# A change to a kernel

A Trainium2 kernel in raw Bass. Each change is traced through the code before it is run; then its result is given, and at the end why.

## The inputs

From the reference program:

~~~python
kernel_name = 'mk_decoder_preln_d2_seqx_r8_749c0c'
~~~

The reference program's inputs, by name, type and shape:

~~~text
x: float32 [4, 256, 256]
ctx_2048: float32 [4, 256, 256]
mask_BxS2_ik0: int32 [4, 256]
L0_attn_Wq: float32 [256, 32, 64]
L0_attn_bq: float32 [32, 64]
L0_attn_Wk: float32 [256, 8, 64]
L0_attn_bk: float32 [8, 64]
L0_attn_Wv: float32 [256, 8, 64]
L0_attn_bv: float32 [8, 64]
L0_attn_Wo: float32 [32, 64, 256]
L0_attn_bo: float32 [256]
L0_attn_sinks: float32 [32]
L0_xattn_Wq: float32 [256, 256]
L0_xattn_bq: float32 [256]
L0_xattn_Wk: float32 [256, 256]
L0_xattn_bk: float32 [256]
L0_xattn_Wv: float32 [256, 256]
L0_xattn_bv: float32 [256]
L0_xattn_Wo: float32 [256, 256]
L0_xattn_bo: float32 [256]
L0_xattn_ln_gamma: float32 [256]
L0_xattn_ln_beta: float32 [256]
L0_xattn_residual_scale: float32 []
L0_ffn_router_weight: float32 [8, 256]
L0_ffn_gate_up_proj: float32 [8, 352, 256]
L0_ffn_down_proj: float32 [8, 256, 176]
L0_ffn_sh_gate_w: float32 [704, 256]
L0_ffn_sh_up_w: float32 [704, 256]
L0_ffn_sh_down_w: float32 [256, 704]
L0_ffn_shared_gate_w: float32 [1, 256]
L1_attn_wq: float32 [2048, 256]
L1_attn_bq: float32 [2048]
L1_attn_wk: float32 [2048, 256]
L1_attn_bk: float32 [2048]
L1_attn_wv: float32 [2048, 256]
L1_attn_bv: float32 [2048]
L1_attn_wo: float32 [256, 2048]
L1_attn_bo: float32 [256]
L1_attn_ln_g: float32 [256]
L1_attn_ln_b: float32 [256]
L1_xattn_Wh: float32 [2, 128, 128]
L1_xattn_wg_w: float32 [256, 256]
L1_xattn_wo_w: float32 [256, 256]
L1_xattn_gn_gamma: float32 [256]
L1_xattn_gn_beta: float32 [256]
L1_ffn_W_q: float32 [256, 128]
L1_ffn_keys: float32 [2, 64, 64]
L1_ffn_down_embed: float32 [512, 256]
L1_ffn_up_embed: float32 [512, 256]
L1_ffn_gate_w: float32 [256, 1024]
L1_ffn_up_w: float32 [256, 1024]
L1_ffn_down_w: float32 [1024, 256]
~~~

## The kernel

This version passes the check below. Parts that the changes do not touch are left out, as marked.

~~~python
from contextlib import ExitStack
import numpy as np
import concourse.bass as bass
import concourse.mybir as mybir
from concourse.alu_op_type import AluOpType as ALU
F32 = mybir.dt.float32
F32R = mybir.dt.float32r
BF16 = mybir.dt.bfloat16
U32 = mybir.dt.uint32
ACT = mybir.ActivationFunctionType
AX = mybir.AxisListType
P = 128
B, S, D = 4, 256, 256
T = B * S
NT = T // P
KD = D // P
NC = 512
NH2 = T // NC
# ... lines 19 to 47 left out
class Kernel:
# ... lines 49 to 51 left out
        self.xn = self.sb(ctx, "xn", [P, NT, D])
# ... lines 53 to 66 left out
    def fetch(self, eng, src, *groups):
        for group in groups:
            for name, shape, _ in AHEAD[group]:
                tile = self.tile[name]
                where = src[name] if name in src else src[name[:-1]][int(name[-1])]
                eng.dma_start(tile[tuple([slice(None)] * len(shape))], where).then_inc(self.arrived[group], 16)
    def wait(self, eng, group):
        eng.wait_ge(self.arrived[group], 16 * len(AHEAD[group]))
    def sb(self, ctx, name, shape, dt=F32):
        return ctx.enter_context(self.nc.sbuf_tensor("sb_" + name, shape, dt))
    def ps(self, ctx, name, n=NC):
        return ctx.enter_context(self.nc.psum_tensor(name, [P, n], F32))
    def sem(self, name):
        s = self.nc.alloc_semaphore(name=name)
        self.sems.append(s)
        return s
# ... lines 83 to 95 left out
def split_product(nc, out, a, b, start, stop, **kw):
    for i, (p, q) in enumerate(((1, 0), (0, 1), (0, 0))):
        ins = nc.tensor.matmul(out, a[p], b[q], start=start and i == 0, stop=stop and i == 2, **kw)
    return ins
HALF = NT // 2
def row_stats(nc, dve, k, src, done, turn, half):
    tiles = range(half * HALF, (half + 1) * HALF)
    for t in tiles:
        nc.vector.bn_stats(k.stats[:, t, :], src[:, t, :]).then_inc(done, 1)
    dve.wait_ge(done, (turn * 2 + half) * 2 * HALF + HALF)
    for t in tiles:
        nc.vector.bn_aggr(k.mv[:, t, :], k.stats[:, t, :]).then_inc(done, 1)
def root_ready(turn, half):
    return 1 + 2 * (turn * 2 + half + 1)
def row_scale(nc, dve, k, src, dst, rstd_ready, turn, half, out_sem):
    dve.wait_ge(rstd_ready, root_ready(turn, half))
    for t in range(half * HALF, (half + 1) * HALF):
        nc.vector.tensor_scalar(dst[:, t, :], src[:, t, :], k.mv[:, t, 0:1], k.rstd[:, t:t + 1],
                                ALU.subtract, ALU.mult).then_inc(out_sem, 1)
def row_scale_by(nc, dve, k, src, by, plus, mid, dst, done, rstd_ready, turn, half, mid_sem, count, out_sem):
    tiles = range(half * HALF, (half + 1) * HALF)
    dve.wait_ge(done, (turn * 2 + half + 1) * 2 * HALF)
    for t in tiles:
        nc.vector.scalar_tensor_tensor(out=mid[:, t, :], in0=src[:, t, :], scalar=k.mv[:, t, 0:1], in1=by(t),
                                       op0=ALU.subtract, op1=ALU.mult).then_inc(mid_sem, 1)
    dve.wait_ge(rstd_ready, root_ready(turn, half))
    for n, t in enumerate(tiles):
        dve.wait_ge(mid_sem, count + n + 1)
        nc.vector.scalar_tensor_tensor(out=dst[:, t, :], in0=mid[:, t, :], scalar=k.rstd[:, t:t + 1], in1=plus(t),
                                       op0=ALU.mult, op1=ALU.add).then_inc(out_sem, 1)
def norm_rows(nc, dve, k, src, dst, done, rstd_ready, turn, out_sem):
    for half in range(2):
        row_stats(nc, dve, k, src, done, turn, half)
    for half in range(2):
# ... lines 130 to 132 left out
def inverse_root(nc, pool, k, done, rstd_ready, turn, eps=LN_EPS, halves=range(2)):
    for half in halves:
        cols = slice(half * HALF, (half + 1) * HALF)
        pool.wait_ge(done, (turn * 2 + half + 1) * 2 * HALF)
        nc.gpsimd.tensor_scalar(k.ve[:, cols], k.mv[:, cols, 1], eps, None, ALU.add).then_inc(rstd_ready, 1)
        pool.wait_ge(rstd_ready, root_ready(turn, half) - 1)
        nc.gpsimd.tensor_tensor(k.rstd[:, cols], k.ve[:, cols], k.minus_half[:, cols], ALU.pow).then_inc(rstd_ready, 1)
# ... lines 140 to 148 left out
def attention_0(nc, k, src):
    with ExitStack() as ctx:
        sb = lambda name, shape, dt=F32: k.sb(ctx, "a0_" + name, shape, dt)
# ... lines 152 to 154 left out
        parts = lambda name, shape: [sb(f"{name}_{part}", shape, F32R) for part in ("high", "low")]
# ... lines 156 to 160 left out
        qT = [[sb(f"qT{i}{j}", [P, T]) for j in range(A0_PAIRS)] for i in range(2)]
# ... lines 162 to 176 left out
        pp = k.ps(ctx, "a0_pp")
        pS = [k.ps(ctx, f"a0_pS{i}") for i in range(2)]
# ... lines 179 to 184 left out
        sem = lambda name: k.sem("a0_" + name)
# ... lines 186 to 189 left out
        scored, maxed, probs, turnedP, PT_ready = (sem("scored"), sem("maxed"), sem("probs"),
# ... lines 191 to 236 left out
        def _(pool):
# ... lines 238 to 240 left out
            def project(G, par, c):
                pool.wait_ge(roped, G * 6 + c + 1)
                if c < 4:
                    half = c % 2
                    nc.gpsimd.tensor_tensor(qT[par][c // 2][:, half * NC:(half + 1) * NC],
                                            t1[c % 2][:, :, :].rearrange("p b s -> p (b s)"),
                                            t2[c % 2][:, :, :].rearrange("p b s -> p (b s)"),
                                            ALU.add).then_inc(chunk, 1)
                else:
                    half = c - 4
                    pool.wait_ge(chunk, G * NCH + c)
                    nc.gpsimd.tensor_tensor(kr[:, :, :], t1[c % 2][:, :, :], t2[c % 2][:, :, :],
                                            ALU.add).then_inc(kr_done, 1)
# ... lines 254 to 259 left out
            def low(counter, n, whole, part, done):
                pool.wait_ge(counter, n)
                nc.gpsimd.tensor_tensor(part[1][:, :], whole, part[0][:, :], ALU.subtract).then_inc(done, 1)
# ... lines 263 to 278 left out
        def _(act):
# ... lines 280 to 292 left out
            for j in (0, 2, 1, 3):
                act.wait_ge(turned, (j % NH2) + 1)
                high_of(nc, part_of(k.xs[0], j), turn_banks[j][:, :]).then_inc(x_high, 1)
            def exps(G, par, u):
                U = G * A0_U + u
# ... lines 298 to 300 left out
                for h in range(2):
                    out = nc.scalar.activation(Pm[u % 4][:, h, :], nS[u % 2][:, h, :], ACT.Exp,
                                               bias=nm[(u // 2) % 4][:, 2 * (u % 2) + h:2 * (u % 2) + h + 1],
                                               scale=-1.0)
                out.then_inc(probs, 1)
            def evac_PT(G, u):
                U = G * A0_U + u
# ... lines 308 to 335 left out
        def _(dve):
# ... lines 337 to 345 left out
            for t in range(NT):
                nc.vector.tensor_tensor(k.x[:, t, :], k.x[:, t, :], bo[:, :], ALU.add).then_inc(bo_in, 1)
            dve.wait_ge(bo_in, NT)
            def rope(G, par, c):
                n = c % 2
                bias = w[par][:, A0_W - A0_NB + c // 2:A0_W - A0_NB + c // 2 + 1]
# ... lines 352 to 362 left out
                nc.vector.scalar_tensor_tensor(out=t2[n][hi, :, :], in0=a[lo], scalar=bias[lo],
                                               in1=cs(sinq, lo), op0=ALU.add, op1=ALU.mult).then_inc(roped, 1)
            def values(t):
                dve.wait_ge(valued, t + 1)
                nc.vector.tensor_tensor(v[:, :, t, 0:A0_D], v_banks[t % 4][:, :].rearrange("p (g n) -> p g n", g=A0_G),
                                        bv[:, :].rearrange("p (g n) -> p g n", g=A0_G), ALU.add).then_inc(v_ready, 1)
            def sinks(G, par):
# ... lines 370 to 372 left out
                nc.vector.tensor_scalar(nsink[par][:, :], w[par][:, sink:sink + A0_R], -1.0, None,
                                        ALU.mult).then_inc(ns_ready, 1)
            def maxima(G, par, u):
                U, j = G * A0_U + u, u // 2
                k.wait(dve, "a0")
                dve.wait_ge(scored, U + 1)
# ... lines 379 to 395 left out
            def outputs(G, j):
# ... lines 397 to 399 left out
                nc.vector.tensor_tensor(den[:, 0, :], o[:, :, A0_D], es[j % 4][:, :], ALU.add).then_inc(den_ready, 1)
# ... lines 401 to 405 left out
                nc.vector.tensor_tensor(O[j % 2][:, :, :], o[:, :, 0:A0_D],
                                        den[:, 1, :].rearrange("p (h o) -> p h o", o=1).to_broadcast([P, A0_R, A0_D]),
                                        ALU.mult).then_inc(O_ready, 1)
            def add_y(G, j):
# ... lines 410 to 412 left out
                nc.vector.tensor_tensor(k.x[:, j, :], pY[:, 0:D], k.x[:, j, :], ALU.add).then_inc(added, 1)
# ... lines 414 to 447 left out
        def _(pe):
            k.wait(pe, "ident")
            turn_rows(nc, pe, k, turn_banks, xn_ready, 0, turned)
            def chunk_of(G, par, c):
# ... lines 452 to 457 left out
                for d in range(KD):
                    off = (d * A0_PAIRS * P + col) if c < 4 else (A0_NQ + d * P)
                    out = split_product(nc, pp[:, :], [g[:, off:off + P] for g in ws[par]],
                                        [x[:, d, half * NC:(half + 1) * NC] for x in k.xs],
                                        start=(d == 0), stop=(d == KD - 1))
                out.then_inc(proj, 1)
            def values_of(t):
                if t >= 4:
                    pe.wait_ge(v_ready, t - 3)
                for d in range(KD):
                    out = split_product(nc, v_banks[t % 4][:, :], [x[:, d, t * P:(t + 1) * P] for x in k.xs],
                                        [g[:, d * NC:(d + 1) * NC] for g in wvs],
                                        start=(d == 0), stop=(d == KD - 1))
                out.then_inc(valued, 1)
            def scores(G, par, u):
                U, b, qt, pair = G * A0_U + u, u // 4, (u // 2) % 2, u % 2
# ... lines 474 to 477 left out
                c = b * S + qt * P
                nc.tensor.matmul(pS[u % 2][:, :], qT[par][pair][:, c:c + P],
                                 kz[par][:, b, :, :].rearrange("p h s -> p (h s)"),
                                 start=True, stop=True).then_inc(scored, 1)
            def values_at(G, t):
                return v[:, G, t, :] if isinstance(G, int) else v[:, bass.ds(G, 1), t, :].rearrange("p g n -> p (g n)")
            def turn_P(G, u):
                U = G * A0_U + u
# ... lines 486 to 513 left out
            def project_out(G, par, j):
# ... lines 515 to 519 left out
                for c in range(2):
                    out = split_product(nc, pY[:, 0:D], [g[:, c * P:(c + 1) * P] for g in OT[j % 2]],
# ... lines 522 to 554 left out
def norm_and_turn(nc, k, ctx, tag, banks, eps=LN_EPS, split=False, whole=True):
    sem = lambda name: k.sem(f"{tag}_{name}")
    ln, rstd_ready, xn_ready, turned, xT_ready = (sem("ln"), sem("rstd_ready"), sem("xn_ready"),
                                                  sem("turned"), sem("xT_ready"))
    def on_vector(dve):
        norm_rows(nc, dve, k, k.x, k.xn, ln, rstd_ready, 0, xn_ready)
# ... lines 561 to 568 left out
    def part(tile, j):
        return tile[:, j // NH2, (j % NH2) * NC:(j % NH2 + 1) * NC]
    BY_HALF = (0, 2, 1, 3)
    def on_scalar(act):
        for j in BY_HALF:
            act.wait_ge(turned, (j % NH2) + 1)
            if whole:
                nc.scalar.copy(part(k.xT, j), banks[j][:, :]).then_inc(xT_ready, 1)
            if split:
                high_of(nc, part(k.xs[0], j), banks[j][:, :]).then_inc(high_ready, 1)
    def lows_on_vector(dve):
        for i, j in enumerate(BY_HALF):
            dve.wait_ge(high_ready, i + 1)
            low_of(nc, part(k.xs[1], j), part(k.xT, j) if whole else banks[j][:, :], part(k.xs[0], j))\
                .then_inc(low_ready, 1)
    if split:
        return on_vector, on_gpsimd, on_tensor, on_scalar, lows_on_vector, low_ready
    return on_vector, on_gpsimd, on_tensor, on_scalar, (ln, rstd_ready, xn_ready, xT_ready)
X0_H, X0_D = 16, 16
X0_HM = P // X0_D
X0_U = 2 * X0_H // 2
X0_CLIP = 50.0
def cross_attention_0(nc, k, src):
    with ExitStack() as ctx:
        sb = lambda name, shape, dt=F32: k.sb(ctx, "x0_" + name, shape, dt)
        w = k.tile["x0_w"]
        cT = k.tile["ctxT"]
        cols = k.tile["x0_cols"]
        rows = k.tile["x0_rows"]
# ... lines 598 to 613 stand in the diff
        pOT = k.ps(ctx, "x0_pOT")
        pY = [k.ps(ctx, f"x0_pY{i}") for i in range(2)]
        sem = lambda name: k.sem("x0_" + name)
        on_vector, on_gpsimd, on_tensor, on_scalar, (ln, rstd_ready, xn_ready, xT_ready) = \
# ... lines 618 to 623 stand in the diff
        rec_ready, O_ready, turnedO, OT_ready = sem("rec_ready"), sem("O_ready"), sem("turnedO"), sem("OT_ready")
        projected, shaped, scaled, dn, summed = (sem("projected"), sem("shaped"), sem("scaled"), sem("dn"),
                                                 sem("summed"))
        block = ctx.enter_context(nc.Block())
# ... lines 628 to 648 stand in the diff
            k.wait(act, "x0")
# ... lines 650 to 665 stand in the diff
                if U < B * X0_U:
                    kt = u % 2
                    act.wait_ge(clip_done, U + 1)
                    if U == 0:
                        act.wait_ge(consts, 3)
                    if U >= 6:
                        act.wait_ge(weighed, (U - 6) // 2 + 1)
                    nc.scalar.activation(PT[U % 6][:, :, :], clipped[U % 2][:, :, :], ACT.Exp,
                                         scale=keep[:, 2 * b + kt:2 * b + kt + 1],
                                         bias=drop[:, 2 * b + kt:2 * b + kt + 1]).then_inc(probs, 1)
                    if u == 4 and b + 1 < B:
                        queries_out(b + 1)
                for qt in range(2):
                    r = U - X0_U - 8 - qt
                    if r >= 0 and r % X0_U == 0:
                        j = 2 * (r // X0_U) + qt
                        act.wait_ge(turnedO, j + 1)
                        nc.scalar.copy(OT[qt][:, :, :].rearrange("p c q -> p (c q)"), pOT[:, 0:2 * P])\
                            .then_inc(OT_ready, 1)
        @block.vector
# ... lines 686 to 691 stand in the diff
            nc.vector.tensor_scalar(drop[:, :], keep[:, :], 1.0, X0_CLIP, ALU.subtract, ALU.mult).then_inc(consts, 1)
            dve.wait_ge(xn_ready, NT)
            for t in range(NT):
                nc.vector.tensor_tensor(k.x[:, t, :], k.x[:, t, :], rows[:, 3, :], ALU.add).then_inc(shaped, 1)
            def normalise(b, qt):
                j = 2 * b + qt
                dve.wait_ge(weighed, X0_H // 2 * (b + 1))
                o = pO[qt][:, 0:X0_H * (X0_D + 1)].rearrange("p (h n) -> p h n", h=X0_H)
                nc.vector.reciprocal(rec[:, qt, :], o[:, :, X0_D]).then_inc(rec_ready, 1)
                dve.wait_ge(rec_ready, j + 1)
                if b >= 1:
                    dve.wait_ge(turnedO, j - 1)
                nc.vector.tensor_tensor(O[qt][:, :, :], o[:, :, 0:X0_D],
                                        rec[:, qt, :].rearrange("p (h o) -> p h o", o=1).to_broadcast([P, X0_H, X0_D]),
                                        ALU.mult).then_inc(O_ready, 1)
            def scale_delta(b, qt):
                j = 2 * b + qt
                dve.wait_ge(projected, j + 1)
                nc.vector.tensor_tensor(delta[:, j, :], pY[qt][:, 0:D], rows[:, 1, :],
                                        ALU.add).then_inc(scaled, 1)
                dve.wait_ge(scaled, 2 * j + 1)
                nc.vector.tensor_scalar(delta[:, j, :], delta[:, j, :], rs[:, 0:1], None, ALU.mult)\
                    .then_inc(scaled, 1)
            def add_normed(half):
                dve.wait_ge(scaled, (half + 1) * NT)
                row_stats(nc, dve, k, delta, ln, 1, half)
                if half == 0:
                    dve.wait_ge(shaped, NT)
# ... lines 720 to 733 stand in the diff
                        dve.wait_ge(probs, U - 1)
                    nc.vector.tensor_scalar(clipped[U % 2][:, :, :].rearrange("p h s -> p (h s)"), pS[U % 2][:, :],
                                            X0_CLIP, -X0_CLIP, ALU.min, ALU.max).then_inc(clip_done, 1)
                for qt in range(2):
                    r = U - X0_U - 3
                    if r >= 0 and r % X0_U == 0:
                        normalise(r // X0_U, qt)
# ... lines 741 to 748 stand in the diff
            k.wait(pe, "x0")
            k.wait(pe, "ctx")
            for m in range(KD):
                for half in range(NH2):
                    for d in range(KD):
                        out = nc.tensor.matmul(front[2 * m + half][:, :], w[:, 1, d, m * P:(m + 1) * P],
                                               cT[:, d, half * NC:(half + 1) * NC], start=(d == 0), stop=(d == KD - 1))
                    out.then_inc(keyed, 1)
            for t in range(NT):
                for d in range(KD):
                    out = nc.tensor.matmul(back[t // 2][:, (t % 2) * D:(t % 2 + 1) * D], cT[:, d, t * P:(t + 1) * P],
                                           w[:, 2, d, :], start=(d == 0), stop=(d == KD - 1))
                if t % 2 == 1:
                    out.then_inc(valued, 1)
            pe.wait_ge(k_out, 4)
            on_tensor(pe)
            def project_queries(b):
# ... lines 766 to 772 stand in the diff
                                               k.xT[:, d, b * S:(b + 1) * S], start=(d == 0), stop=(d == KD - 1))
                out.then_inc(proj, 1)
# ... lines 775 to 787 stand in the diff
                if n == 0:
                    pe.wait_ge(v_out, NT)
                    pe.wait_ge(ones_set, 1)
                if pair == 0:
                    if b >= 1:
                        pe.wait_ge(O_ready, 2 * b)
                for h in range(2):
                    c0 = (2 * pair + h) * (X0_D + 1)
                    for qt in range(2):
                        for kt in range(2):
                            out = nc.tensor.matmul(pO[qt][:, c0:c0 + X0_D + 1],
                                                   PT[(2 * n + kt) % 6][:, h, qt * P:(qt + 1) * P],
                                                   v[:, 2 * b + kt, 2 * pair + h, :], start=(kt == 0), stop=(kt == 1))
                out.then_inc(weighed, 1)
            def turn_O(b, qt):
                j = 2 * b + qt
                pe.wait_ge(O_ready, j + 1)
                if j >= 1:
                    pe.wait_ge(OT_ready, j)
                for c in range(KD):
                    out = nc.tensor.transpose(pOT[:, c * P:(c + 1) * P],
                                              O[qt][:, c * X0_HM:(c + 1) * X0_HM, :].rearrange("p h n -> p (h n)"),
                                              k.tile["ident"][:, :])
                out.then_inc(turnedO, 1)
            def project_out(b, qt):
                j = 2 * b + qt
                pe.wait_ge(OT_ready, j + 1)
                if b >= 1:
                    pe.wait_ge(scaled, 2 * (j - 2) + 1)
                for c in range(KD):
                    out = nc.tensor.matmul(pY[qt][:, 0:D], OT[qt][:, c, :], w[:, 3, c, :],
# ... lines 819 to 821 left out
            for U in range(B * X0_U + 12):
                b, u = U // X0_U, U % X0_U
                if U < B * X0_U:
                    scores(U)
                    if u == 4 and b + 1 < B:
                        project_queries(b + 1)
                if U % 2 == 0 and 0 <= (U - 4) // 2 < B * X0_H // 2 and U >= 4:
                    weigh((U - 4) // 2)
                for qt in range(2):
                    r = U - X0_U - 8 - qt
                    if r >= 0 and r % X0_U == 0:
                        turn_O(r // X0_U, qt)
                    r = U - X0_U - 9 - qt
                    if r >= 0 and r % X0_U == 0:
                        project_out(r // X0_U, qt)
# ... lines 837 to 843 left out
def experts_0(nc, k, src):
    with ExitStack() as ctx:
        sb = lambda name, shape, dt=F32: k.sb(ctx, "m0_" + name, shape, dt)
# ... lines 847 to 856 left out
        combT = sb("combT", [M0_COLS, T])
        zeros = sb("zeros", [P, NC], BF16)
        gu = [k.tile[f"m0_gu{i}"] for i in range(2)]
        dn = [k.tile[f"m0_dn{i}"] for i in range(2)]
        cw = [sb(f"cw{i}", [P, T]) for i in range(2)]
        parts = lambda name, shape: [sb(f"{name}_{part}", shape, F32R) for part in ("high", "low")]
        gus = [parts(f"gu{i}", [P, 2 * D]) for i in range(2)]
        dns = [parts(f"dn{i}", [P, D]) for i in range(2)]
        sg = [sb(f"sg{i}", [P, NC]) for i in range(2)]
        hu = [sb(f"hu{h}", [P, NC]) for h in range(2)]
        hT = [sb(f"hT{h}", [P, NC]) for h in range(2)]
        hs = [parts(f"h{i}", [P, T]) for i in range(2)]
# ... lines 869 to 871 left out
        table = nc.dram_tensor("m0_table", (M0_COLS, M0_PER, T), F32, kind="Internal").ap()
        sem = lambda name: k.sem("m0_" + name)
# ... lines 874 to 889 left out
        def tiles(eng, step):
            step(0, 0)
            step(1, 1)
            with eng.Fori(0, PAIRS) as i:
# ... lines 894 to 901 left out
        def _(sp):
            sp.wait_ge(combT_ready, 2)
            spread_rows = combT[:, :].rearrange("e (o t) -> e o t", o=1).to_broadcast([M0_COLS, M0_PER, T])
# ... lines 905 to 918 left out
            def per_granule(rows, n):
                g = rows[bass.ds(n * (P // M0_GRAN), P // M0_GRAN)]
                return g.rearrange("(g o) t -> g o t", o=1).to_broadcast([P // M0_GRAN, M0_GRAN, T])
# ... lines 922 to 932 left out
        def _(act):
# ... lines 934 to 951 left out
            for h in range(2):
                act.wait_ge(turnedC, 1)
                nc.scalar.copy(combT[:, h * NC:(h + 1) * NC], acc[1 + h][0:M0_COLS, :]).then_inc(combT_ready, 1)
            def step(n, par):
# ... lines 956 to 963 left out
                for h in range(2):
                    act.wait_ge(h_ready, 2 * n + h + 1)
                    high_of(nc, hs[par][0][:, h * NC:(h + 1) * NC], hT[h][:, :]).then_inc(h_high, 1)
            tiles(act, step)
        @block.vector
        def _(dve):
# ... lines 970 to 995 left out
            nc.vector.tensor_scalar(gap[:, :, 1:2], lg[:, :, M0_E:M0_E + 1], -1.0, None, ALU.mult).then_inc(gates, 1)
# ... lines 997 to 1003 left out
            nc.vector.tensor_scalar(eg[:, :, :], eg[:, :, :], 1.0, None, ALU.add).then_inc(comb_ready, 1)
# ... lines 1005 to 1007 left out
            nc.vector.tensor_scalar(eg[:, :, 0:1], eg[:, :, 0:1], 1.0, None, ALU.subtract).then_inc(comb_ready, 1)
            dve.wait_ge(comb_ready, 6)
            nc.vector.tensor_tensor(share[:, :, 2:3], eg[:, :, 0:1], share[:, :, 0:1], ALU.mult).then_inc(comb_ready, 1)
# ... lines 1011 to 1018 left out
            nc.vector.tensor_tensor(comb[:, :, 0:M0_E], hot[:, :, 0, :], hot[:, :, 1, :], ALU.add).then_inc(comb_ready, 1)
            def times_up(n, par):
                for h in range(2):
# ... lines 1022 to 1024 left out
                    nc.vector.tensor_tensor(hu[h][:, :], sg[h][:, :], pu[h][:, :], ALU.mult).then_inc(up_done, 1)
            def times_combine(n, par):
                dve.wait_ge(cw_in[par], arrivals(n, par, 0))
                for h in range(2):
# ... lines 1029 to 1031 left out
                    nc.vector.tensor_tensor(hT[h][:, :], hu[h][:, :], cw[par][:, h * NC:(h + 1) * NC],
                                            ALU.mult).then_inc(h_ready, 1)
# ... lines 1034 to 1042 left out
            for a in range(4):
                nc.vector.tensor_tensor(k.x[:, 2 * a:2 * a + 2, :], acc[a][:, :].rearrange("p (t n) -> p t n", t=2),
                                        k.x[:, 2 * a:2 * a + 2, :], ALU.add).then_inc(added, 1)
# ... lines 1046 to 1105 left out
def attention_1(nc, k, src):
    with ExitStack() as ctx:
        sb = lambda name, shape, dt=F32: k.sb(ctx, "a1_" + name, shape, dt)
# ... lines 1109 to 1111 left out
        parts = lambda name, shape: [sb(f"{name}_{part}", shape, F32R) for part in ("high", "low")]
# ... lines 1113 to 1118 left out
        qT = [sb(f"qT{i}", [P, T]) for i in range(2)]
        kT = [sb(f"kT{i}", [P, T]) for i in range(2)]
# ... lines 1121 to 1131 left out
        pp = [k.ps(ctx, f"a1_pp{i}") for i in range(2)]
        pS = [k.ps(ctx, f"a1_pS{i}") for i in range(2)]
# ... lines 1134 to 1138 left out
        sem = lambda name: k.sem("a1_" + name)
# ... lines 1140 to 1148 left out
        scored, maxed, probs, turnedP, PT_ready = (sem("scored"), sem("maxed"), sem("probs"),
# ... lines 1150 to 1169 left out
        def arrived(eng, H, par, sems):
            if not isinstance(H, int):
                eng.wait_ge(sems[par], (H + (2 - par)) * 8 - 16)
            elif H >= 2:
                eng.wait_ge(sems[par], 16 * (H // 2))
# ... lines 1175 to 1195 left out
        def _(pool):
# ... lines 1197 to 1200 left out
            def low(counter, n, whole, part, done, by=1):
                pool.wait_ge(counter, n)
                nc.gpsimd.tensor_tensor(part[1][:, :], whole, part[0][:, :], ALU.subtract).then_inc(done, by)
            def w_low(X, par):
                low(w_high, X + 1, w[par][:, 0:2 * KD * P], ws[par], w_split)
            def project(X, par):
                for c in range(4):
                    pool.wait_ge(roped, X * 4 + (c + 1))
                    dst, half = (qT, kT)[c // 2][par], c % 2
                    nc.gpsimd.tensor_tensor(dst[:, half * NC:(half + 1) * NC],
                                            t1[c % 2][:, :, :].rearrange("p b s -> p (b s)"),
                                            t2[c % 2][:, :, :].rearrange("p b s -> p (b s)"),
                                            ALU.add).then_inc(chunk, 1)
# ... lines 1214 to 1228 left out
        def _(act):
# ... lines 1230 to 1243 left out
            for j in (0, 2, 1, 3):
                act.wait_ge(turned, (j % NH2) + 1)
                high_of(nc, part_of(k.xs[0], j), turn_banks[j][:, :]).then_inc(x_high, 1)
            def values(X, c):
# ... lines 1248 to 1251 left out
                nc.scalar.copy(v[:, :, 2 * n:2 * n + 2, 0:P],
                               pp[c % 2][:, :].rearrange("p (t h n) -> p h t n", t=2, h=2)).then_inc(v_ready, 1)
            def swap(X, par, c):
# ... lines 1255 to 1258 left out
                bias = w[par][:, A1_W - 2 + kind:A1_W - 1 + kind]
                lo, hi = slice(0, 64), slice(64, 128)
                for a, b in ((lo, hi), (hi, lo)):
                    out = nc.scalar.activation(t2[n][a, :, :].rearrange("p b s -> p (b s)"), pp[n][b, :], ACT.Identity,
                                               bias=bias[b])
                out.then_inc(swapped, 1)
            def step(H, par, first=False, last=False, drain=False):
# ... lines 1266 to 1273 left out
                for b in range(A1_U if not drain else 2):
# ... lines 1275 to 1280 left out
                    if not drain:
                        act.wait_ge(maxed, H * A1_U + (b + 1))
                        nc.scalar.activation(Pm[b % 2][:, 0:P], nS[b % 2][:, 0:P], ACT.Exp,
                                             bias=nm[b % 2][:, 0:1], scale=-1.0)
                        nc.scalar.activation(Pm[b % 2][:, P:3 * P], nS[b % 2][:, P:3 * P], ACT.Exp,
                                             bias=nm[b % 2][:, 1:2], scale=-1.0).then_inc(probs, 1)
# ... lines 1287 to 1301 left out
        def _(dve):
# ... lines 1303 to 1315 left out
            def base_tile(t):
                nc.vector.tensor_tensor(k.x[:, t, :], k.x[:, t, :], rows[:, 2, :], ALU.add).then_inc(based, 1)
                dve.wait_ge(based, NT + 2 * t + 1)
                nc.vector.tensor_tensor(k.x[:, t, :], k.x[:, t, :], hn[:, t, :], ALU.add).then_inc(based, 1)
            def rope(X, par, c):
                n, kind = c % 2, c // 2
                bias = w[par][:, A1_W - 2 + kind:A1_W - 1 + kind]
# ... lines 1323 to 1326 left out
                nc.vector.tensor_tensor(t2[n][:, :, :], t2[n][:, :, :], table(1), ALU.mult).then_inc(roped, 1)
            def maxima(H, b):
                dve.wait_ge(scored, H * A1_U + (b + 1))
# ... lines 1330 to 1334 left out
                nc.vector.tensor_tensor_reduce(nS[b % 2][:, P:3 * P], pS[b % 2][:, P:3 * P], cmask[:, P:3 * P], -1.0,
                                               3.0e38, ALU.add, ALU.min, nm[b % 2][:, 1:2]).then_inc(maxed, 1)
# ... lines 1337 to 1350 left out
            def add_y(H, u):
# ... lines 1352 to 1354 left out
                nc.vector.tensor_tensor(k.x[:, 2 * u:2 * u + 2, :], pY[:, :].rearrange("p (c n) -> p c n", c=2),
                                        k.x[:, 2 * u:2 * u + 2, :], ALU.add).then_inc(added, 1)
# ... lines 1357 to 1387 left out
        def _(pe):
# ... lines 1389 to 1415 left out
            def scores(H, par, b):
# ... lines 1417 to 1422 left out
                nc.tensor.matmul(pS[b % 2][:, P:3 * P], qT[par][:, c + P:c + S], kT[par][:, c:c + S],
                                 start=True, stop=True).then_inc(scored, 1)
# ... lines 1425 to 1488 left out
def retention_1(nc, k, src):
    with ExitStack() as ctx:
        sb = lambda name, shape, dt=F32: k.sb(ctx, "x1_" + name, shape, dt)
# ... lines 1492 to 1504 left out
        sem = lambda name: k.sem("x1_" + name)
# ... lines 1506 to 1508 left out
        scored, raw_ready, A_ready, weighed, O_ready = (sem("scored"), sem("raw_ready"), sem("A_ready"),
# ... lines 1510 to 1520 left out
        def _(act):
# ... lines 1522 to 1539 left out
            for h in range(X1_H):
                for st in range(2):
                    act.wait_ge(weighed, 2 * h + st + 1)
                    nc.scalar.copy(O[:, st:NT:2, h * P:(h + 1) * P],
                                   ba[2 * h + st][:, :].rearrange("p (b n) -> p b n", b=B)).then_inc(O_ready, 1)
            for j in (0, 2, 1, 3):
                act.wait_ge(turned, (j % NH2) + 1)
                nc.scalar.copy(k.xT[:, j // NH2, (j % NH2) * NC:(j % NH2 + 1) * NC], bb[j][:, :]).then_inc(mT_ready, 1)
        @block.vector
        def _(dve):
            on_vector(dve)
            k.wait(dve, "x1")
            for h in range(X1_H):
                dve.wait_ge(scored, h + 1)
                nc.vector.tensor_tensor(raw[:, h, :], bb[h][:, 0:3 * P], decay[:, h, :], ALU.mult).then_inc(raw_ready, 1)
                dve.wait_ge(raw_ready, 2 * h + 1)
                nc.vector.scalar_tensor_tensor(out=A[:, h, 0:3 * P], in0=raw[:, h, :], scalar=-1.0, in1=raw[:, h, :],
                                               op0=ALU.mult, op1=ALU.max).then_inc(raw_ready, 1)
# ... lines 1558 to 1560 left out
            for t in range(NT):
                nc.vector.tensor_tensor(Wg[:, t, :], W[:, t, :], rows[:, 0, :], ALU.mult).then_inc(shaped, 1)
                nc.vector.tensor_tensor(Wb[:, t, :], W[:, t, :], rows[:, 1, :], ALU.mult).then_inc(shaped, 1)
# ... lines 1564 to 1570 left out
            for g in range(4):
                dve.wait_ge(projected, g + 1)
                nc.vector.tensor_tensor(k.x[:, 2 * g:2 * g + 2, :], ba[g][:, :].rearrange("p (t n) -> p t n", t=2),
                                        k.x[:, 2 * g:2 * g + 2, :], ALU.add).then_inc(added, 1)
            dve.wait_ge(added, 4)
        @block.tensor
        def _(pe):
# ... lines 1578 to 1612 left out
            for h in range(X1_H):
# ... lines 1614 to 1619 left out
                out.then_inc(scored, 1)
# ... lines 1621 to 1644 left out
def memory_1(nc, k, src):
    with ExitStack() as ctx:
        sb = lambda name, shape, dt=F32: k.sb(ctx, "f1_" + name, shape, dt)
# ... lines 1648 to 1673 left out
        parts = lambda name, shape: [sb(f"{name}_{part}", shape, F32R) for part in ("high", "low")]
# ... lines 1675 to 1681 left out
        sem = lambda name: k.sem("f1_" + name)
# ... lines 1683 to 1709 left out
        def _(pool):
# ... lines 1711 to 1714 left out
            def sum_of_scalars(i):
# ... lines 1716 to 1719 left out
                else:
                    pool.wait_ge(hot_used, i)
                    nc.gpsimd.tensor_tensor(PW[:, j, :], PW[:, j, :], hota[i % 3][:, :], ALU.add).then_inc(hot_used, 1)
            n = 0
            of_scalar = 0
            for j in POOL_TILES:
                for c in range(F1_TOP):
                    out = PW[:, j, :] if c == 0 else hotp[c % 2][:, :]
                    nc.gpsimd.tensor_scalar(out, iota[:, :], expert[:, j, c:c + 1], ex[:, j, c:c + 1],
                                            ALU.is_equal, ALU.mult).then_inc(pool_step, 1)
# ... lines 1730 to 1741 left out
        def _(act):
# ... lines 1743 to 1767 left out
            for s in range(2):
                for half in range(NH2):
                    act.wait_ge(queried, 2 * s + half + 1)
                    nc.scalar.copy(QI[:, half * NC:(half + 1) * NC, s], acc[2 * s + half][0:F1_R, :]).then_inc(QI_ready, 1)
            spread = 0
            for n in range(TILES):
# ... lines 1774 to 1785 left out
                for h in range(2):
                    act.wait_ge(h_ready, 2 * n + h + 1)
                    high_of(nc, hs[n % 2][0][:, h * NC:(h + 1) * NC], hT[h][:, :]).then_inc(h_high, 1)
# ... lines 1789 to 1796 left out
        def _(dve):
            on_vector(dve)
            k.wait(dve, "f1")
            done = [0]
            def link(ins, wait=True):
                done[0] += 1
                ins.then_inc(step_done, 1)
                if wait:
                    dve.wait_ge(step_done, done[0])
# ... lines 1806 to 1809 left out
            def tile_of(n, between=lambda part: None):
# ... lines 1811 to 1813 left out
                for h in range(2):
# ... lines 1815 to 1818 left out
                    nc.vector.tensor_tensor(hT[h][:, :], sg[h][:, :], pu[h][:, :], ALU.mult).then_inc(h_ready, 1)
# ... lines 1820 to 1837 left out
            def best_sums():
                dve.wait_ge(step_done, done[0])
# ... lines 1840 to 1845 left out
                nc.vector.tensor_tensor(ex[:, :, :], best[:, :, :], best[:, :, 0:1].to_broadcast([P, NT, F1_TOP]),
                                        ALU.subtract).then_inc(best_ready, 1)
# ... lines 1848 to 1868 left out
            def mix():
# ... lines 1870 to 1874 left out
                nc.vector.tensor_scalar(nex[:, :, :], ex[:, :, :], -1.0, None, ALU.mult).then_inc(mix_ready, 1)
                dve.wait_ge(mix_ready, 1)
            summed = [0, 0]
            def spread_weight(i):
# ... lines 1879 to 1881 left out
                link(nc.vector.tensor_scalar(hotv[i % 3][:, :], iota[:, :], expert[:, j, c:c + 1], ex[:, j, c:c + 1],
                                             ALU.is_equal, ALU.mult), wait=False)
            def add_weight(i, after):
# ... lines 1885 to 1891 left out
                if c == F1_TOP - 1:
                    dve.wait_ge(step_done, done[0])
                    dve.sem_inc(built, 1)
            def spread_weights(first, last):
                dve.wait_ge(step_done, done[0])
# ... lines 1897 to 1928 left out
            for a in range(4):
                nc.vector.tensor_tensor(k.x[:, 2 * a:2 * a + 2, :], acc[a][:, :].rearrange("p (t n) -> p t n", t=2),
                                        k.x[:, 2 * a:2 * a + 2, :], ALU.add).then_inc(added, 1)
# ... lines 1932 to 2028 left out
    half = A0_D // 2
# ... lines 2030 to 2074 left out
    half = P // 2
# ... lines 2076 to 2123 left out
~~~

## The check

Each version is built for the chip and then run in the instruction-level simulator with its race detector on. The run must end, and the outputs must be finite and agree with the reference within bounds. A version can fail by a data race, a semaphore race, a deadlock, NaN or inf, wrong values, a read of memory that it has not written, or a refusal by the build. The simulator fills memory that was never written with NaN and refuses most reads of bytes that still belong to an earlier tile.

## Change 1, to the kernel above

~~~diff
--- before.py
+++ after.py
@@ -598,16 +598,17 @@
         hmask, rs, mask = k.tile["x0_hmask"], k.tile["x0_rs"], k.tile["x0_mask"]
         keep = sb("keep", [P, NT])
         drop = sb("drop", [P, NT])
-        qT = sb("qT", [P, KD, S])
-        qz = [sb(f"qz{i}", [P, X0_H, S]) for i in range(2)]
-        kT = sb("kT", [P, KD, T])
+        parts = lambda name, shape: [sb(f"{name}_{part}", shape, F32R) for part in ("high", "low")]
+        qT = [parts(f"qT{i}", [P, KD, S]) for i in range(2)]
+        qz = [parts(f"qz{m}", [P, X0_HM, S]) for m in range(KD)]
+        kT = parts("kT", [P, KD, T])
         v = sb("v", [P, NT, X0_H, X0_D + 1])
         clipped = [sb(f"clipped{i}", [P, 2, S]) for i in range(2)]
         PT = [sb(f"PT{i}", [P, 2, S]) for i in range(6)]
         rec = sb("rec", [P, 2, X0_H])
         O = [sb(f"O{i}", [P, X0_H, X0_D]) for i in range(2)]
         OT = [sb(f"OT{i}", [P, KD, P]) for i in range(2)]
-        delta = sb("delta", [P, NT, D])
+        delta = k.xn
         pp = k.ps(ctx, "x0_pp")
         pS = [k.ps(ctx, f"x0_pS{i}") for i in range(2)]
         pO = [k.ps(ctx, f"x0_pO{i}") for i in range(2)]
@@ -618,6 +619,7 @@
             norm_and_turn(nc, k, ctx, "x0", [pS[0], pS[1], pO[0], pO[1]])
         front, back = [pS[0], pS[1], pO[0], pO[1]], [pp, pOT, pY[0], pY[1]]
         ones_set = sem("ones_set")
+        k_high, q_high, qz_first = sem("k_high"), sem("q_high"), sem("qz_first")
         consts, keyed, k_out, valued, v_out = sem("consts"), sem("keyed"), sem("k_out"), sem("valued"), sem("v_out")
         proj, q_out, qz_ready = sem("proj"), sem("q_out"), sem("qz_ready")
         scored, clip_done, probs, weighed = sem("scored"), sem("clip_done"), sem("probs"), sem("weighed")
@@ -628,21 +630,25 @@
         @block.sync
         def _(sp):
             k.fetch(sp, src, "a1", "x1", "f1")
+        def spread_heads(eng, b, m, done):
+            for part in range(2):
+                eng.tensor_tensor(qz[m][part][:, :, :],
+                                  qT[b % 2][part][:, m:m + 1, :].to_broadcast([P, X0_HM, S]),
+                                  hmask[:, :].rearrange("p (h o) -> p h o", o=1).to_broadcast([P, X0_HM, S]),
+                                  ALU.mult).then_inc(done, 1)
         @block.gpsimd
         def _(pool):
             nc.gpsimd.memset(v[:, :, :, X0_D:X0_D + 1], 1.0).then_inc(ones_set, 1)
             on_gpsimd(pool)
             k.wait(pool, "x0")
             for b in range(B):
-                pool.wait_ge(q_out, 2 * b + 2)
-                if b >= 2:
-                    pool.wait_ge(scored, X0_U * (b - 1))
                 for m in range(KD):
-                    nc.gpsimd.tensor_tensor(
-                        qz[b % 2][:, m * X0_HM:(m + 1) * X0_HM, :],
-                        qT[:, m:m + 1, :].to_broadcast([P, X0_HM, S]),
-                        hmask[:, :].rearrange("p (h o) -> p h o", o=1).to_broadcast([P, X0_HM, S]),
-                        ALU.mult).then_inc(qz_ready, 1)
+                    if (b, m) != (0, 0):
+                        if m == 0 or b == 0:
+                            pool.wait_ge(q_out, b + 1)
+                        if b >= 1:
+                            pool.wait_ge(scored, X0_U * (b - 1) + X0_U // 2 * (m + 1))
+                        spread_heads(nc.gpsimd, b, m, qz_ready)
             inverse_root(nc, pool, k, ln, rstd_ready, 1)
         @block.scalar
         def _(act):
@@ -650,16 +656,18 @@
             for m in range(KD):
                 for half in range(NH2):
                     act.wait_ge(keyed, 2 * m + half + 1)
-                    nc.scalar.activation(kT[:, m, half * NC:(half + 1) * NC], front[2 * m + half][:, :], ACT.Identity,
-                                         bias=cols[:, 2 + m:3 + m]).then_inc(k_out, 1)
+                    nc.scalar.activation(kT[0][:, m, half * NC:(half + 1) * NC], front[2 * m + half][:, :], ACT.Identity,
+                                         bias=cols[:, 2 + m:3 + m]).then_inc(k_high, 1)
             on_scalar(act)
             def queries_out(b):
                 act.wait_ge(proj, b + 1)
-                if b >= 1:
-                    act.wait_ge(qz_ready, 2 * b)
+                if b >= 2:
+                    act.wait_ge(qz_ready, 4 * (b - 1) - 2)
+                    if b == 2:
+                        act.wait_ge(qz_first, 2)
                 for m in range(KD):
-                    nc.scalar.activation(qT[:, m, :], pp[:, m * S:(m + 1) * S], ACT.Identity,
-                                         bias=cols[:, m:m + 1]).then_inc(q_out, 1)
+                    nc.scalar.activation(qT[b % 2][0][:, m, :], pp[:, m * S:(m + 1) * S], ACT.Identity,
+                                         bias=cols[:, m:m + 1]).then_inc(q_high, 1)
             queries_out(0)
             for U in range(B * X0_U + 10):
                 b, u = U // X0_U, U % X0_U
@@ -686,6 +694,13 @@
         def _(dve):
             on_vector(dve)
             k.wait(dve, "x0")
+            for m in range(KD):
+                for half in range(NH2):
+                    dve.wait_ge(k_high, 2 * m + half + 1)
+                    cols_ = slice(half * NC, (half + 1) * NC)
+                    nc.vector.scalar_tensor_tensor(out=kT[1][:, m, cols_], in0=front[2 * m + half][:, :],
+                                                   scalar=cols[:, 2 + m:3 + m], in1=kT[0][:, m, cols_],
+                                                   op0=ALU.add, op1=ALU.subtract).then_inc(k_out, 1)
             nc.vector.tensor_scalar(rs[:, :], rs[:, :], 0.0, 0.3, ALU.max, ALU.min).then_inc(consts, 1)
             nc.vector.tensor_scalar(keep[:, :], mask[:, :], 0.5, None, ALU.is_gt).then_inc(consts, 1)
             dve.wait_ge(consts, 2)
@@ -720,14 +735,28 @@
                 row_scale_by(nc, dve, k, delta, lambda t: rows[:, 2, :], lambda t: k.x[:, t, :], delta, k.x,
                              ln, rstd_ready, 1, half, summed, half * HALF, dn)
                 dve.wait_ge(dn, (half + 1) * HALF)
+            def queries_low(b):
+                dve.wait_ge(q_high, 2 * b + 2)
+                for m in range(KD):
+                    out = nc.vector.scalar_tensor_tensor(out=qT[b % 2][1][:, m, :], in0=pp[:, m * S:(m + 1) * S],
+                                                         scalar=cols[:, m:m + 1], in1=qT[b % 2][0][:, m, :],
+                                                         op0=ALU.add, op1=ALU.subtract)
+                out.then_inc(q_out, 1)
             bv = rows[:, 0, :].rearrange("p (h n) -> p h n", h=X0_H)
             for t in range(NT):
                 dve.wait_ge(valued, t // 2 + 1)
                 nc.vector.tensor_tensor(v[:, t, :, 0:X0_D],
                                         back[t // 2][:, (t % 2) * D:(t % 2 + 1) * D].rearrange("p (h n) -> p h n", h=X0_H),
                                         bv, ALU.add).then_inc(v_out, 1)
+            queries_low(0)
+            dve.wait_ge(q_out, 1)
+            spread_heads(nc.vector, 0, 0, qz_first)
             for U in range(B * X0_U + 12):
                 b, u = U // X0_U, U % X0_U
+                if u == 6 and b + 1 < B:
+                    queries_low(b + 1)
+                if U == (B - 1) * X0_U + 4:
+                    add_normed(0)
                 if U < B * X0_U:
                     dve.wait_ge(scored, U + 1)
                     if U >= 2:
@@ -741,8 +770,6 @@
                     r = U - X0_U - 10 - qt
                     if r >= 0 and r % X0_U == 0:
                         scale_delta(r // X0_U, qt)
-                        if r // X0_U == 1 and qt == 1:
-                            add_normed(0)
             add_normed(1)
         @block.tensor
         def _(pe):
@@ -766,7 +793,7 @@
                 if b == 0:
                     pe.wait_ge(v_out, 2)
                 else:
-                    pe.wait_ge(q_out, 2 * b)
+                    pe.wait_ge(q_out, b)
                 for m in range(KD):
                     for d in range(KD):
                         out = nc.tensor.matmul(pp[:, m * S:(m + 1) * S], w[:, 0, d, m * P:(m + 1) * P],
@@ -775,13 +802,17 @@
             def scores(U):
                 b, u = U // X0_U, U % X0_U
                 h, kt = 2 * (u // 2), u % 2
-                if u == 0:
-                    pe.wait_ge(qz_ready, 2 * b + 2)
+                if u % (X0_U // 2) == 0:
+                    if U == 0:
+                        pe.wait_ge(qz_first, 2)
+                    else:
+                        pe.wait_ge(qz_ready, 4 * b + 2 * (u // (X0_U // 2)))
                 if U >= 2:
                     pe.wait_ge(clip_done, U - 1)
-                nc.tensor.matmul(pS[U % 2][:, :], kT[:, h // X0_HM, b * S + kt * P:b * S + (kt + 1) * P],
-                                 qz[b % 2][:, h:h + 2, :].rearrange("p h s -> p (h s)"),
-                                 start=True, stop=True).then_inc(scored, 1)
+                m = h // X0_HM
+                split_product(nc, pS[U % 2][:, :], [g[:, m, b * S + kt * P:b * S + (kt + 1) * P] for g in kT],
+                              [g[:, h % X0_HM:h % X0_HM + 2, :].rearrange("p h s -> p (h s)") for g in qz[m]],
+                              start=True, stop=True).then_inc(scored, 1)
             def weigh(n):
                 b, pair = n // (X0_H // 2), n % (X0_H // 2)
                 pe.wait_ge(probs, 2 * n + 2)
~~~

### Trace

1. Hunks in order.
- Tensors: `qT`, `qz` and `kT` become F32R high/low pairs. `qT` is double-buffered by b, and `qz` is indexed by m instead of by b. `delta` becomes `k.xn`.
- Semaphores: `k_high`, `q_high` and `qz_first` are new. `q_out` moves to VectorE, one per b; `k_out` moves to VectorE.
- Pool: `spread_heads` fills `qz[m]`, skipping (0,0), with new waits.
- ScalarE: writes only the high parts, with new waits in `queries_out`.
- VectorE: gains the `kT` low loop, `queries_low` and `spread_heads(nc.vector, 0, 0, qz_first)`; `add_normed(0)` moves to U = 52.
- TensorE: `project_queries` waits `q_out >= b`; `scores` has new waits and uses `split_product`.

2. Space and shapes. `qT` was 2*256*4 = 2048 B and is now four of these, 8192 B. `qz` was 2*16384 B and is now 4*8192 B, unchanged. `kT` goes from 8192 to 16384 B, and `delta` gives back 8192 B. Growth is 6144 B per partition. Most allocations are left out, so the total cannot be formed. `k.xn` is `[P, NT, D]` in F32, exactly the old `delta`.

3. Operand legality. ScalarE writes F32R from PSUM. The low parts take `in0` from PSUM and `in1` from SBUF, which is one PSUM tensor input; the PSUM page warns only against two. `cols[:, 2 + m:3 + m]` is a [P,1] pointer scalar. All operands start at partition 0, so the differing-quadrant hazard does not arise. Pool touches only SBUF: `qT`, `hmask`, `qz`. The printed `low` in `attention_0` already has Pool read and write F32R parts. Both matmul operands are F32R, 128 stationary columns by 2*256 = 512 moving columns, one bank. The products (1,0), (0,1), (0,0) go to one bank with `start` only on the first and `stop` on the last.

4. `kT`. ScalarE waits `keyed`, writes `kT[0]`, and increments `k_high` to 4. VectorE waits `2 * m + half + 1`, reads the same `front` bank and increments `k_out`. Could TensorE overwrite a `front` bank while VectorE reads it? `pe.wait_ge(k_out, 4)` precedes `on_tensor(pe)`, whose transposes reuse those banks. Can ScalarE and VectorE collide on a bank? Each bank is read by VectorE only after ScalarE's read of it completed. Is there a start-up cycle? VectorE's `on_vector` needs only Pool's root; ScalarE's `k_high` comes before `on_scalar`; TensorE's `keyed` needs neither. VectorE therefore reaches `k_out` = 4, and TensorE goes on.

5. First queries. `project_queries(0)` waits `v_out >= 2`, freeing `pp` (`back[0]`). ScalarE writes `qT[0][0]`, `q_high` = 2. VectorE, after the v loop, runs `queries_low(0)`; only the last instruction increments `q_out`, but VectorE's queue is strict FIFO, so m = 0 is finished too. `dve.wait_ge(q_out, 1)` orders its own read, needed because the Trainium skill's VectorE page says DRAIN does not make a same-engine read-after-write safe. Two spreads raise `qz_first` to 2; `scores(0)` waits 2. Is `pS[0]` still being read as a turn bank then? `qz_first` follows `q_high`, which follows ScalarE's `on_scalar` in its queue, so no.

6. `qz` counts. Pool's total after (b,m) is 4b + 2m: (0,1) gives 2, (1,0) 4, (1,1) 6, (3,1) 14. TensorE at U = 8 waits 2, U = 16 waits 4, U = 24 waits 6, U = 56 waits 14. These agree. Overwrite: (1,0) waits `scored >= 8`, and U = 0..7 are heads 0 to 7, all of `qz[0]`; (1,1) waits 16; (3,0) waits 40; (3,1) waits 48. `scored` is attached to the last of the three products, and matmuls complete in order. The VectorE write of `qz[0]` precedes Pool's through `qz_first` and `scored`.

7. `qT` reuse. `queries_out(2)` writes `qT[0][0]`; readers for b = 0 were VectorE's spread of m = 0 (`qz_first` 2) and Pool's m = 1 (`qz_ready` 4*1-2 = 2). Both are waited. `queries_out(3)` waits 4*2-2 = 6, which is Pool's (1,1). `queries_low` writes the low part after `q_high`, hence after the same waits. Its own earlier read of the high part is ordered through `q_out` and Pool.

8. `pp` reuse. `project_queries(1)` waits `q_out >= 1`, `project_queries(3)` waits 3, each after VectorE's last read of the preceding b. VectorE reads only once `q_high` reaches 2b+2, after ScalarE's both reads. No bank overlap remains.

9. Deadlock, middle trip. VectorE at U = 22 stops in `queries_low(2)` for `q_high` 6. ScalarE gets there after exp 20, needing clip 21 (done), `weighed` 8 and `proj` 3. TensorE issues `project_queries(2)` after `scores(20)`, needing clip 19 and `q_out` 2, set at VectorE's U = 6. `weigh(7)` sits at TensorE's U = 18. Its inputs are ready. At U = 6 the same chain needs clip 5 and `proj` 2, which are both reachable.

10. Moved `add_normed(0)` at U = 52. It waits `scaled >= 8`: `scale_delta(1, 1)` ran at U = 43, so 8 is there. It then needs Pool's root, queued behind all spreads. The last spread (3,1) needs `scored` 48, available from clip 46 or so, and `q_out` 4 from VectorE's U = 38. Neither depends on U >= 52, so Pool proceeds on `ln` 24. At the old place U = 43 VectorE would have waited on `scored` 48 behind its own clips; the move avoids that. The next `scale_delta` is at U = 58, tiles 4 and up. `add_normed(1)` follows U = 75, `scaled` 16.

11. `delta = k.xn`. VectorE's first write waits `projected >= 1`, a matmul far behind the transposes that read `xn` on TensorE, which complete in order. VectorE's own `xn` writes are waited with `xn_ready, NT`. Within the printed section nothing later reads the normalised `xn`; the matmul uses `k.xT`.

12. Values. High is the rounded sum with bias, low is the same sum minus high; multiplying by the head mask, as before, leaves the spread parts consistent. Dropping low*low is a tiny error.

13. Weighing: no fault was found. The riskiest access is the single-buffered `qz[m]` rewrite, closed by `pool.wait_ge(scored, X0_U * (b - 1) + X0_U // 2 * (m + 1))`. The remaining doubt is the unsummable 6144 B of growth. The forecast is a pass.

Verdict before the run: it passes the check (chance of passing: 86 in 100).

### Result

The version passed the check.

## Why change 1 passed

A near version failed with a semaphore race:

~~~text
SemaphoreRace: PE (I-4922) waits for semaphore $167 x0_qz_ready >= 2, which can be met by DVE (I-4540) (incremented it to 1), DVE (I-4541) (incremented it to 2) and also by Pool (I-4201) (incremented it to 3), Pool (I-4202) (incremented it to 4): on hardware the wait may pass after either.
~~~

From that version to this one:

~~~diff
--- before.py
+++ after.py
@@ -620,5 +620,5 @@
         front, back = [pS[0], pS[1], pO[0], pO[1]], [pp, pOT, pY[0], pY[1]]
         ones_set = sem("ones_set")
-        k_high, q_high = sem("k_high"), sem("q_high")
+        k_high, q_high, qz_first = sem("k_high"), sem("q_high"), sem("qz_first")
         consts, keyed, k_out, valued, v_out = sem("consts"), sem("keyed"), sem("k_out"), sem("valued"), sem("v_out")
         proj, q_out, qz_ready = sem("proj"), sem("q_out"), sem("qz_ready")
@@ -631,10 +631,10 @@
         def _(sp):
             k.fetch(sp, src, "a1", "x1", "f1")
-        def spread_heads(eng, b, m):
+        def spread_heads(eng, b, m, done):
             for part in range(2):
                 eng.tensor_tensor(qz[m][part][:, :, :],
                                   qT[b % 2][part][:, m:m + 1, :].to_broadcast([P, X0_HM, S]),
                                   hmask[:, :].rearrange("p (h o) -> p h o", o=1).to_broadcast([P, X0_HM, S]),
-                                  ALU.mult).then_inc(qz_ready, 1)
+                                  ALU.mult).then_inc(done, 1)
         @block.gpsimd
         def _(pool):
@@ -649,5 +649,5 @@
                         if b >= 1:
                             pool.wait_ge(scored, X0_U * (b - 1) + X0_U // 2 * (m + 1))
-                        spread_heads(nc.gpsimd, b, m)
+                        spread_heads(nc.gpsimd, b, m, qz_ready)
             inverse_root(nc, pool, k, ln, rstd_ready, 1)
         @block.scalar
@@ -663,5 +663,7 @@
                 act.wait_ge(proj, b + 1)
                 if b >= 2:
-                    act.wait_ge(qz_ready, 4 * (b - 1))
+                    act.wait_ge(qz_ready, 4 * (b - 1) - 2)
+                    if b == 2:
+                        act.wait_ge(qz_first, 2)
                 for m in range(KD):
                     nc.scalar.activation(qT[b % 2][0][:, m, :], pp[:, m * S:(m + 1) * S], ACT.Identity,
@@ -749,5 +751,5 @@
             queries_low(0)
             dve.wait_ge(q_out, 1)
-            spread_heads(nc.vector, 0, 0)
+            spread_heads(nc.vector, 0, 0, qz_first)
             for U in range(B * X0_U + 12):
                 b, u = U // X0_U, U % X0_U
@@ -802,5 +804,8 @@
                 h, kt = 2 * (u // 2), u % 2
                 if u % (X0_U // 2) == 0:
-                    pe.wait_ge(qz_ready, 4 * b + 2 * (u // (X0_U // 2)) + 2)
+                    if U == 0:
+                        pe.wait_ge(qz_first, 2)
+                    else:
+                        pe.wait_ge(qz_ready, 4 * b + 2 * (u // (X0_U // 2)))
                 if U >= 2:
                     pe.wait_ge(clip_done, U - 1)
~~~

The weak place is the first fill of `qz[0]`. VectorE does it, through `spread_heads(nc.vector, 0, 0, qz_first)`, while Pool does every other spread and counts `qz_ready`. Pool's (0,1) spread waits only `q_out` 1, so nothing orders it against VectorE's spread.

In the near version both engines incremented `qz_ready`. The message names PE waiting `x0_qz_ready >= 2`, which DVE's two increments or Pool's two could meet. The count would then reach 2 with `qz[0]` still unwritten, and `scores(0)` could read it. The rule comes from the message: a wait must not be satisfiable by either one engine's increments or another's that are unordered against them.

Here VectorE's spread counts on `qz_first` alone, and `scores` waits `qz_first` 2 at U = 0. Only Pool raises `qz_ready`, in its queue's order: 2 after (0,1), 4 after (1,0), 6 after (1,1), up to 14 after (3,1). TensorE's waits 2 at U = 8, 4 at U = 16 and 14 at U = 56 each name one state.

ScalarE's reuse of `qT[0]` at b = 2 needs both spreads of b = 0 to have read it, so it waits `4 * (b - 1) - 2` = 2 and `qz_first` 2. That the same split is enough on a chip was not run.

The trace in hindsight. The forecast was right. Step 6 decided it, by counting `qz_ready` from Pool alone and matching TensorE's waits; step 5 closed `qz_first`. Neither asked whether two engines could raise one counter, the near version's fault, though the counts given settle it. One list in step 7 is short: "`queries_out(2)` writes `qT[0][0]`; readers for b = 0 were VectorE's spread of m = 0 (`qz_first` 2) and Pool's m = 1 (`qz_ready` 4*1-2 = 2)" omits a third reader, VectorE's `queries_low(0)`, which precedes that spread in its queue; the step's last sentence does name that read, and the wait on `qz_first` covers it too. The pass settles the space doubt of steps 2 and 13. Step 2's total rested on left-out allocations.

To carry over. When part of a buffer's filling moves to a second engine, check whether both engines increment the same semaphore without an order between these increments; if so, a wait for less than the total of those unordered increments may not say which part is written.
